# A change to a kernel

A Trainium2 kernel in Tile for eight cores. Each change is traced through the code before it is run; then its result is given, and at the end why.

## The reference

~~~python
import numpy as np
import jax
import jax.numpy as jnp
def _softmax(x, axis=-1):
    return jax.nn.softmax(x, axis=axis)
def _gelu(x):
    return jax.nn.gelu(x, approximate=True)
def _silu(x):
    return jax.nn.silu(x)
def _sigmoid(x):
    return jax.nn.sigmoid(x)
def _layernorm(x, axis=-1, eps=1e-05):
    m = jnp.mean(x, axis=axis, keepdims=True)
    v = jnp.var(x, axis=axis, keepdims=True)
    return (x - m) / jnp.sqrt(v + eps)
def _scatter_add(tgt, idx, src, axis=0):
    return tgt.at[idx].add(src)
def _segment_sum(src, seg, n):
    return jax.ops.segment_sum(src, seg, n)
kernel_name = 'mk_adj_preln_d2_adj_r2_8f6950'
def setup_float32(seed: int=0):
    np.random.seed(seed)
    _w = jnp.asarray
    def _rec_inputs():
        import jax
        import jax.numpy as jnp
        _gk = jax.random.key(0)
        x = -0.0005207 + 1.001 * jax.random.normal(jax.random.fold_in(_gk, 1), (2048, 128), jnp.float32)
        _a = jax.random.bernoulli(jax.random.fold_in(_gk, 2), 0.0078125, (2048, 2048))
        _af = _a.astype(jnp.float32)
        adj = _af
        return (x, adj)
    x, adj = _rec_inputs()
    def _L0_gnn_setup():
        import jax, jax.numpy as jnp
        import numpy as np
        N = 8192
        U = 128
        AVG_DEGREE = 32
        key = jax.random.key(0)
        kx, ka, kw = jax.random.split(key, 3)
        x = jax.random.normal(kx, (N, U), dtype=jnp.float32)
        adj = (jax.random.uniform(ka, (N, N)) < AVG_DEGREE / N).astype(jnp.float32)
        W = jax.random.normal(kw, (U, U), dtype=jnp.float32) * 0.05
        b = jnp.zeros((U,), dtype=jnp.float32)
        return {'x': x, 'adj': adj, 'W': W, 'b': b}
    _L0_gnn_all = _L0_gnn_setup()
    _L0_gnn_in = {k: v for k, v in _L0_gnn_all.items() if k in ('W', 'b')}
    del _L0_gnn_all
    def _L1_gnn_setup():
        import jax, jax.numpy as jnp
        import numpy as np
        N_NODE = 2048
        N_FEA_IN = 128
        N_FEA_OUT = 128
        key = jax.random.key(0)
        k_x, k_a, k_w, k_att = jax.random.split(key, 4)
        stdv_w = 1.0 / np.sqrt(N_FEA_OUT)
        stdv_a = 1.0 / np.sqrt(2 * N_FEA_OUT)
        X = jax.random.normal(k_x, (N_NODE, N_FEA_IN), dtype=jnp.float32)
        A = jax.random.uniform(k_a, (N_NODE, N_NODE), dtype=jnp.float32)
        W = jax.random.uniform(k_w, (N_FEA_IN, N_FEA_OUT), minval=-stdv_w, maxval=stdv_w, dtype=jnp.float32)
        a = jax.random.uniform(k_att, (1, 2 * N_FEA_OUT), minval=-stdv_a, maxval=stdv_a, dtype=jnp.float32)
        return {'X': X, 'A': A, 'W': W, 'a': a}
    _L1_gnn_all = _L1_gnn_setup()
    _L1_gnn_in = {k: v for k, v in _L1_gnn_all.items() if k in ('W', 'a')}
    del _L1_gnn_all
    return {'x': x, 'adj': adj, 'L0_gnn_W': _L0_gnn_in['W'], 'L0_gnn_b': _L0_gnn_in['b'], 'L1_gnn_W': _L1_gnn_in['W'], 'L1_gnn_a': _L1_gnn_in['a']}
def reference_float32(x, adj, L0_gnn_W, L0_gnn_b, L1_gnn_W, L1_gnn_a):
    import jax
    import jax.numpy as jnp
    def _L0_gnn_ref(x, adj, W, b):
        import jax, jax.numpy as jnp
        import numpy as np
        N = 8192
        U = 128
        AVG_DEGREE = 32
        adj = jax.lax.stop_gradient(adj)
        neigh1 = adj @ x
        x1 = jax.nn.swish(neigh1 @ W + b)
        neigh2 = adj @ x1
        x2 = jax.nn.swish(neigh2 @ W + b)
        return x2
    def _L1_gnn_ref(X, A, W, a):
        import jax, jax.numpy as jnp
        import numpy as np
        N_NODE = 2048
        N_FEA_IN = 128
        N_FEA_OUT = 128
        XW = jnp.matmul(X, W)
        f = W.shape[1]
        s_col = jnp.matmul(XW, a[0, :f])
        s_row = jnp.matmul(XW, a[0, f:])
        Z1 = jax.nn.leaky_relu(s_row[:, None] + s_col[None, :], negative_slope=0.01)
        den = jnp.exp(Z1)
        num = jnp.matmul(A, den)
        att = jnp.where(num != 0, den / jnp.where(num != 0, num, 1.0), 0.0)
        H = jnp.matmul(A, jnp.matmul(att, XW))
        return H
    h = jnp.maximum(_layernorm(x, axis=-1), 0.0)
    x = x + _L0_gnn_ref(h, adj, L0_gnn_W, L0_gnn_b)
    h = jnp.maximum(_layernorm(x, axis=-1), 0.0)
    x = x + _L1_gnn_ref(h, adj, L1_gnn_W, L1_gnn_a)
    return x
_drawn_inputs = setup_float32
def setup_float32(seed=0):
    import zlib
    import numpy as np
    out = dict(_drawn_inputs(seed))
    spreads = {'L0_gnn_b': (0.0, 0.1)}
    factors = {'L1_gnn_a': 6.568}
    for name, (base, spread) in spreads.items():
        noise = np.random.default_rng([zlib.crc32(name.encode()), seed]).standard_normal(out[name].shape)
        drawn = base * np.exp(spread * noise) if base else spread * noise
        out[name] = jnp.asarray(drawn.astype(out[name].dtype))
    for name, factor in factors.items():
        out[name] = (out[name] * factor).astype(out[name].dtype)
    return out
def setup_inputs():
    return {k: jnp.asarray(v).astype(jnp.bfloat16) for k, v in setup_float32(0).items()}
def reference(**inputs):
    out = reference_float32(**{k: v.astype(jnp.float32) for k, v in inputs.items()})
    return jax.tree.map(lambda v: v.astype(jnp.bfloat16), out)
~~~

## The kernel

This version passes the check below.

~~~python
from contextlib import ExitStack
import concourse.bass as bass
from concourse import mybir
from concourse.masks import make_identity
P = 128
R = 8
BF = mybir.dt.bfloat16
F32 = mybir.dt.float32
ACT = mybir.ActivationFunctionType
ALU = mybir.AluOpType
ENG = mybir.EngineType
AX = mybir.AxisListType
G = [list(range(8))]
CORES = ("core_a", "core_b", "hbm")
def input_shard_spec():
    return {"x": (CORES, None), "adj": (CORES, None)}
def kernel(tc, ins, outs):
    nc = tc.nc
    out = outs[0]
    with tc.sbuf_pool(name="main", bufs=1) as pool, tc.psum_pool(name="ps", bufs=1) as psp:
        def sb(shape, dt, name):
            return pool.tile(shape, dt, name=name)
        def rot(shape, dt, tag, bufs, name):
            return pool.tile(shape, dt, tag=tag, bufs=bufs, name=name)
        banks = {"tp": 2, "vy": 2, "num": 4}
        def ps(shape, dt, tag, name):
            return psp.tile(shape, dt, tag=tag, bufs=banks[tag], name=name)
        g1_all = [sb([P, R, P], BF, f"g1_all{a}") for a in range(2)]
        z1_cuts = [(0, 0, 64), (0, 64, P), (1, 0, 64), (1, 64, P)]
        z1_all = [sb([P, R, hi - lo], BF, f"z1_all{c}_{lo}") for c, lo, hi in z1_cuts]
        e_all = sb([P, R, 2], BF, "e_all")
        s_all = sb([P, R, 4], F32, "s_all")
        ebc_all = sb([P, R, 256], BF, "ebc_all")
        xw_all = sb([P, R, 2, P], BF, "xw_all")
        y0_all = sb([P, R, P], BF, "y0_all")
        y1_all = sb([P, 4, P], BF, "y1_all")
        y2_all = [sb([P, 4, 64], BF, f"y2_all{f}") for f in range(2)]
        o_cuts = [(0, 0, 32), (0, 32, 64), (1, 0, 32), (1, 32, 64)]
        o_all = [sb([hi - lo, R, 2, P], BF, f"o_all{h}_{lo}") for h, lo, hi in o_cuts]
        shared_a = [*g1_all, *z1_all, e_all, s_all, xw_all, ebc_all]
        shared_b = [y0_all, y1_all, *y2_all, *o_all]
        sem_of = {}
        def exchange(tiles, extra=0):
            return tc.collective(replica_groups=G, shared_outs=[t[:] for t in tiles], sems=len(tiles) + extra)
        with tc.manual_schedule(engines={ENG.PE, ENG.DVE, ENG.Activation, ENG.Pool, ENG.SP}), ExitStack() as phase:
            cc = phase.enter_context(exchange(shared_a, -1))
            sem_of.update((id(t), sem) for t, sem in zip(shared_a, cc.sems))
            def send(dst, src, sem, pat):
                return cc.remote_dma_broadcast_einops(dst[:], src, remote_sem=sem, repeat=pat)
            def gather(dst, src, pat, **sizes):
                gather_parts(dst, [(dst[:], src)], pat, **sizes)
            def gather_parts(tile, parts, pat, **sizes):
                sem = sem_of[id(tile)]
                inc = 0
                for dst, src in parts:
                    inc += cc.remote_dma_broadcast_einops(dst, src, remote_sem=sem, repeat=pat, sizes=sizes or None)
                cc.wait_inc(sem, inc, acquire=[tile[:]])
            nc.scalar.preload_act_table_set("silu_and_others")
            x_sb = sb([P, 2, P], BF, "x_sb")
            w0 = sb([P, P], BF, "w0")
            adj_v = ins["adj"][:, :].rearrange("(p a) k -> p a k", a=2)
            adj_sb = sb([P, 2, 2048], BF, "adj_sb")
            def load_adj(eng, c, lo, hi):
                eng.dma_start(out=adj_sb[:, c, lo:hi], in_=adj_v[:, c, lo:hi])
            nc.sync.dma_start(out=x_sb[:], in_=ins["x"][:, :].rearrange("(p a) f -> p a f", a=2))
            load_adj(nc.scalar, 0, 0, 512)
            load_adj(nc.sync, 0, 512, 1024)
            nc.scalar.dma_start(out=w0[:], in_=ins["L0_gnn_W"][:, :])
            load_adj(nc.sync, 0, 1024, 2048)
            load_adj(nc.scalar, 1, 0, 512)
            load_adj(nc.sync, 1, 512, 1024)
            load_adj(nc.scalar, 1, 1024, 1536)
            load_adj(nc.sync, 1, 1536, 2048)
            ident = sb([P, P], BF, "ident")
            make_identity(nc, ident[:])
            brow = sb([1, P], BF, "brow")
            nc.gpsimd.dma_start(out=brow[:], in_=ins["L0_gnn_b"][:].unsqueeze(0))
            junk_in = sb([P, 512], BF, "junk_in")
            nc.vector.memset(junk_in[:], 0.0)
            ones_row = sb([1, P], BF, "ones_row")
            nc.vector.memset(ones_row[:], 1.0)
            eps = sb([P, 1], F32, "eps")
            nc.vector.memset(eps[:], 1e-5)
            neg_half = sb([P, 2], F32, "neg_half")
            nc.vector.memset(neg_half[:], -0.5)
            tiny = sb([P, 1], F32, "tiny")
            nc.vector.memset(tiny[:], 1e-12)
            warm_n = [0]
            def warm(n):
                w = ps([P, 512], F32, "num", f"warm{warm_n[0]}")
                warm_n[0] += 1
                for _ in range(n):
                    nc.tensor.matmul(w[:], junk_in[:, :P], junk_in[:], start=True, stop=True)
            warm(5)
            class Norm:
                def __init__(self, src, tag):
                    self.src = src
                    self.st = [sb([P, 6], F32, f"st_{tag}{a}") for a in range(2)]
                    self.mv = sb([P, 2, 2], F32, f"mv_{tag}")
                    self.lv = sb([P, 2], F32, f"lv_{tag}")
                    self.rs = sb([P, 2], F32, f"rs_{tag}")
                    self.u = [sb([P, P], BF, f"u_{tag}{a}") for a in range(2)]
                def stats(self, a):
                    nc.vector.bn_stats(self.st[a][:], self.src[a])
                def aggr(self, a):
                    nc.vector.bn_aggr(self.mv[:, a, :], self.st[a][:])
                def center(self, a):
                    nc.vector.tensor_scalar(self.u[a][:], self.src[a], self.mv[:, a, 0:1], 0.0, ALU.subtract, ALU.max)
            n1 = Norm([x_sb[:, a, :] for a in range(2)], "l0")
            n1.stats(0)
            n1.stats(1)
            n1.aggr(0)
            n1.aggr(1)
            n1.center(0)
            nc.vector.tensor_scalar(n1.lv[:], n1.mv[:, :, 1], 1e-5, None, ALU.add)
            nc.gpsimd.tensor_tensor(n1.rs[:], n1.lv[:], neg_half[:], ALU.pow)
            n1.center(1)
            atq = [sb([P, 4, 2, P], BF, f"at{q}") for q in range(4)]
            at = [atq[n // 2][:, 2 * (n % 2):2 * (n % 2) + 2, :, :] for n in range(8)]
            def at_k(kt):
                return at[kt // 2][:, kt % 2, :, :].rearrange("p c i -> p (c i)")
            a_tp = {}
            def at_e(kt, i0, w):
                v = at[kt // 2][:, kt % 2, :, :].rearrange("p c (i e) -> p c e i", e=8)
                if w == 2 * P:
                    return [(0, v)]
                if w == 64:
                    return [(0, v[:, 1, 4:, :])]
                return [(0, v[:, 0, :, :]), (P, v[:, 1, :4, :])]
            def a_tp_mm(q, c, ns):
                src = adj_sb[:, c, q * 512:(q + 1) * 512].rearrange("i (r p a) -> i r a p", r=2, a=2)
                if (q, c) not in a_tp:
                    a_tp[q, c] = ps([P, 4, P], BF, "vy" if q > 1 and c else "num", f"tp{q}{c}")
                for n in ns:
                    nc.tensor.transpose(a_tp[q, c][:, n, :], src[:, n // 2, n % 2, :], ident[:])
            def a_evac(q, c, eng):
                if eng is nc.vector:
                    nc.vector.tensor_copy(atq[q][:, :, c, :], a_tp[q, c][:])
                else:
                    nc.scalar.activation(atq[q][:, :, c, :], a_tp[q, c][:], ACT.Copy)
            def a_transpose(q, c, eng):
                a_tp_mm(q, c, range(4))
                a_evac(q, c, eng)
            tph = [ps([P, P], BF, "tp", f"tph{a}") for a in range(2)]
            u1t = [sb([P, P], BF, f"u1t{a}") for a in range(2)]
            gp = [ps([P, P + 1], F32, "vy", f"gp{a}") for a in range(2)]
            g1 = [sb([P, P], BF, f"g1_{a}") for a in range(2)]
            a_tp_mm(0, 0, (0, 1))
            for a in range(2):
                nc.tensor.transpose(tph[a][:], n1.u[a][:], ident[:])
                nc.vector.tensor_copy(u1t[a][:], tph[a][:])
                a_tp_mm(0, 0, (2 + a,))
            a_evac(0, 0, nc.scalar)
            a_tp_mm(1, 0, (0,))
            nc.tensor.matmul(gp[0][:, :P], u1t[0][:], w0[:], start=True, stop=True)
            a_tp_mm(1, 0, (1,))
            nc.tensor.matmul(gp[1][:, :P], u1t[1][:], w0[:], start=True, stop=True)
            a_tp_mm(1, 0, (2, 3))
            bp = gp[1][:, P:]
            nc.tensor.matmul(bp, brow[:], ones_row[:, :1], start=True, stop=True)
            bf32 = sb([P, 1], F32, "bf32")
            nc.vector.tensor_scalar(g1[0][:], gp[0][:, :P], n1.rs[:, 0:1], None, ALU.mult)
            gather(g1_all[0], g1[0][:], "R p f -> S p R f")
            w1x = sb([P, P + 2], BF, "w1x")
            nc.vector.memset(w1x[:1, :1], 0.0)
            nc.scalar.activation(g1[1][:], gp[1][:, :P], ACT.Copy, scale=n1.rs[:, 1:2])
            gather(g1_all[1], g1[1][:], "R p f -> S p R f")
            a_evac(1, 0, nc.vector)
            nc.vector.tensor_copy(bf32[:], bp)
            nc.sync.dma_start(out=w1x[:, :P], in_=ins["L1_gnn_W"][:, :])
            a_bc = sb([P, 2, P], BF, "a_bc")
            nc.sync.dma_start(out=a_bc[:].rearrange("p t f -> p (t f)"), in_=ins["L1_gnn_a"][0, :].partition_broadcast(P))
            for q, c, eng in ((2, 0, nc.scalar), (3, 0, nc.vector), (0, 1, nc.scalar), (1, 1, nc.vector),
                              (2, 1, nc.vector), (3, 1, nc.scalar)):
                a_transpose(q, c, eng)
            junk_w = sb([P, P], BF, "junk_w")
            wcr = sb([P, 2], F32, "wcr")
            def fold(t):
                nc.vector.scalar_tensor_tensor(junk_w[:], w1x[:, :P], 1.0, a_bc[:, t, :], ALU.mult, ALU.mult,
                                               accum_out=wcr[:, t:t + 1])
            fold(0)
            athp = [sb([P, 4, 2, P], BF, f"athp{s}") for s in range(2)]
            packed = {}
            def pack_mm(s, c):
                src = adj_sb[:, c, :].rearrange("j (t n) -> j n t", n=16)
                packed[s, c] = ps([P, 4, P], BF, "num", f"tpp{s}{c}")
                for q in range(4):
                    nc.tensor.transpose(packed[s, c][:, q, :], src[:, 8 * s + 2 * q + 1, :], ident[:])
            def pack_evac(s, c, eng):
                dst = athp[s][:].rearrange("p q h (w c i) -> p q (h w) c i", w=2, c=2)[:, :, :, c, :]
                tp = packed[s, c][:].rearrange("p q (g i) -> p q g i", g=4)
                if eng is nc.vector:
                    nc.vector.tensor_copy(dst, tp)
                else:
                    nc.scalar.activation(dst, tp, ACT.Copy)
            vt = [ps([P, P], F32, "tp", f"vt{c}") for c in range(2)]
            zp = [ps([P, P], F32, "vy", f"zp{c}") for c in range(2)]
            x1t = [sb([P, P], BF, f"x1t{c}") for c in range(2)]
            z1 = [sb([P, P], BF, f"z1_{c}") for c in range(2)]
            def layer1(c, kts):
                for kt in kts:
                    nc.tensor.matmul(vt[c][:], g1_all[kt % 2][:, kt // 2, :], at[kt // 2][:, kt % 2, c, :],
                                     start=kt == 0, stop=kt == 15)
            def project1(c):
                nc.tensor.matmul(zp[c][:], x1t[c][:], w0[:], start=True, stop=True)
                for t, (zc, lo, hi) in zip(z1_all, z1_cuts):
                    if zc == c:
                        nc.vector.tensor_copy(z1[c][:, lo:hi], zp[c][:, lo:hi])
                        gather(t, z1[c][:, lo:hi], "R p f -> S p R f")
            layer1(0, range(0, 16, 2))
            layer1(1, [0, 2])
            layer1(0, range(1, 16, 2))
            nc.scalar.activation(x1t[0][:], vt[0][:], ACT.Silu, bias=bf32[:])
            layer1(1, [4, 6, 8, 10, 12, 14, 1, 3, 5, 7, 9])
            project1(0)
            fold(1)
            nc.vector.tensor_scalar(w1x[:, P:P + 1], wcr[:, 0:1], 0.99, None, ALU.mult)
            nc.vector.tensor_copy(w1x[:, P + 1:P + 2], wcr[:, 1:2])
            layer1(1, [11, 13, 15])
            nc.scalar.activation(x1t[1][:], vt[1][:], ACT.Silu, bias=bf32[:])
            for c in range(2):
                pack_mm(0, c)
                pack_evac(0, c, nc.scalar)
            project1(1)
            v2 = [ps([P, P], F32, "tp", f"v2_{c}") for c in range(2)]
            for c in range(2):
                nc.tensor.matmul(v2[c][:], ones_row[:], brow[:], start=True, stop=False, skip_group_check=True)
            def spread(dst, col):
                nc.tensor.matmul(dst, col.to_broadcast([P, P]), ident[:], start=True, stop=True)
            wbp = ps([P, 2, P], F32, "num", "wbp")
            for t in range(2):
                spread(wbp[:, t, :], w1x[:, P + t:P + t + 1])
            wb = sb([P, 2, P], BF, "wb")
            nc.scalar.activation(wb[:], wbp[:], ACT.Copy)
            def layer2(n, c):
                a, lo, hi = z1_cuts[n]
                for r in range(R):
                    nc.tensor.matmul(v2[c][:, lo:hi], at[r][:, a, c, :], z1_all[n][:, r, :], start=False,
                                     stop=(a == 1 and r == R - 1), skip_group_check=True)
            for n, c in ((0, 0), (0, 1), (1, 0), (1, 1), (2, 0), (3, 0), (2, 1), (3, 1)):
                layer2(n, c)
            x2 = [sb([P, P], F32, f"x2_{a}") for a in range(2)]
            xr = [sb([P, P], F32, f"xr_{a}") for a in range(2)]
            n2 = Norm([t[:] for t in xr], "l1")
            def add_x(a):
                nc.vector.tensor_tensor(xr[a][:], x2[a][:], x_sb[:, a, :], ALU.add)
            for a in range(2):
                nc.scalar.activation(x2[a][:], v2[a][:], ACT.Silu)
            nc.scalar.preload_act_table_set("natural_log_exp_and_others")
            warm(2)
            for c in range(2):
                pack_mm(1, c)
            add_x(0)
            n2.stats(0)
            add_x(1)
            n2.aggr(0)
            n2.stats(1)
            n2.center(0)
            n2.aggr(1)
            n2.center(1)
            nc.scalar.activation(n2.lv[:], n2.mv[:, :, 1], ACT.Ln, bias=eps[:])
            nc.scalar.activation(n2.rs[:], n2.lv[:], ACT.Exp, scale=-0.5)
            rs2, u2 = n2.rs, n2.u
            xres = [sb([P, P], F32, f"xres{h}") for h in range(2)]
            for h, lo, hi in o_cuts:
                for a in range(2):
                    p0 = 2 * lo + a * (hi - lo)
                    nc.sync.dma_start(out=xres[h][p0:p0 + hi - lo, :], in_=xr[a][64 * h + lo:64 * h + hi, :])
            tp2 = [ps([P, P], BF, "tp", f"tp2_{a}") for a in range(2)]
            u2t = [sb([P, P], BF, f"u2t{a}") for a in range(2)]
            cr = sb([P, 2, 2], F32, "cr")
            z = sb([P, 2], F32, "z")
            for a in range(2):
                nc.tensor.transpose(tp2[a][:], u2[a][:], ident[:])
            for t in range(2):
                for a in range(2):
                    junk_cr = sb([P, P], BF, f"junk_cr{t}{a}")
                    nc.vector.scalar_tensor_tensor(junk_cr[:], u2[a][:], 1.0, wb[:, t, :], ALU.mult, ALU.mult,
                                                   accum_out=cr[:, t, a:a + 1])
            nc.vector.tensor_tensor(z[:], cr[:, 1, :], rs2[:], ALU.mult)
            nc.vector.tensor_copy(u2t[0][:], tp2[0][:])
            nc.vector.tensor_copy(u2t[1][:], tp2[1][:])
            warm(2)
            e_own = sb([P, 2], BF, "e_own")
            for a in range(2):
                nc.scalar.activation(e_own[:, a:a + 1], cr[:, 0, a:a + 1], ACT.Exp, scale=rs2[:, a:a + 1])
            gather(e_all, e_own[:], "R p i -> S p R i")
            s_own = sb([P, 4], F32, "s_own")
            nc.scalar.activation(s_own[:, 0:2], z[:], ACT.Exp)
            nc.scalar.activation(s_own[:, 2:4], z[:], ACT.Exp, scale=0.01)
            gather(s_all, s_own[:], "R p i -> S p R i")
            sr_own = sb([P, 2], BF, "sr_own")
            nc.scalar.activation(sr_own[:], z[:], ACT.Exp, scale=0.99)
            xwp = ps([P, 2, P], F32, "tp", "xwp")
            for c in range(2):
                pack_evac(1, c, nc.vector)
            for a in range(2):
                nc.tensor.matmul(xwp[:, a, :], u2t[a][:], w1x[:, :P], start=True, stop=True)
            xw = sb([P, 2, P], BF, "xw")
            for a in range(2):
                nc.scalar.activation(xw[:, a, :], xwp[:, a, :], ACT.Copy, scale=rs2[:, a:a + 1])
            xw_inc = send(xw_all, xw[:], sem_of[id(xw_all)], "R p a f -> S p R a f")
            ebc0 = sb([P, 512], BF, "ebc0")
            eb0 = ps([P, 256], F32, "vy", "eb0")
            eb = ps([P, 512], F32, "tp", "eb")
            for a in range(2):
                spread(eb0[:, a * P:a * P + P], e_all[:, 0, a:a + 1])
            for n in range(4):
                spread(eb[:, n * P:n * P + P], e_all[:, n // 2, n % 2:n % 2 + 1])
            for h in range(2):
                nc.scalar.activation(ebc0[:, h * 256:h * 256 + 256], eb[:, h * 256:h * 256 + 256], ACT.Copy)
            ep = ps([P, 2, P], F32, "num", "ep")
            for a in range(2):
                spread(ep[:, a, :], e_own[:, a:a + 1])
            ebc_own = sb([P, 2, P], BF, "ebc_own")
            nc.scalar.activation(ebc_own[:], ep[:], ACT.Copy)
            xw_inc += send(ebc_all, ebc_own[:].rearrange("p a i -> p (a i)"), sem_of[id(xw_all)], "R p i -> S p R i")
            cc.wait_inc(sem_of[id(xw_all)], xw_inc, acquire=[xw_all[:], ebc_all[:]])
            rp = ps([P, 2, P], F32, "num", "rp")
            for a in range(2):
                nc.tensor.matmul(rp[:, a, :], sr_own[:, a:a + 1].to_broadcast([P, P]), ident[:].rearrange("p (i e) -> p e i", e=8),
                                 start=True, stop=True)
            sr = sb([P, 256], BF, "sr")
            nc.scalar.activation(sr[:], rp[:].rearrange("p a i -> p (a i)"), ACT.Copy)
            ebc = [ebc0[:]] + [ebc_all[:, 2 * c:2 * c + 2, :].rearrange("p r i -> p (r i)") for c in range(1, 4)]
            ath = [sb([P, 2, P], BF, f"ath{n}") for n in range(8)]
            for n in range(8):
                for h, lo, hi in o_cuts:
                    nc.gpsimd.tensor_copy(ath[n][:, h, 2 * lo:2 * hi].rearrange("p (c i) -> p c i", c=2),
                                          at[n][:, 0, :, 64 * h + lo:64 * h + hi])
            dts = [[sb([P, 512], BF, f"d{c}_{k}") for k in range(16)] for c in range(4)]
            def make_d(c, kts):
                for kt in kts:
                    make_d_part(c, kt, ebc[c], 0, 512)
            def make_d_part(c, kt, e, lo, hi):
                r, a = kt // 2, kt % 2
                nc.vector.tensor_scalar(dts[c][kt][:, lo:hi], e[:, lo:hi], s_all[:, r, a:a + 1], s_all[:, r, 2 + a:3 + a],
                                        ALU.mult, ALU.max)
            e_f32 = sb([P, R, 2], F32, "e_f32")
            dns = {}
            def make_dn(r):
                dns[r] = rot([P, 2, 256], BF, "dn", 3, f"dn{r}")
                for a in range(2):
                    nc.vector.tensor_scalar(dns[r][:, a, :], sr[:], e_f32[:, r, a:a + 1], 1.0, ALU.mult, ALU.max)
            nums = {}
            atts = {}
            def full(r):
                return r, (0, 1), 0, 256
            def part(r, h, js=(0, 1)):
                return r, js, (0, 192)[h], (192, 64)[h]
            padded = {}
            part7 = [part(7, 0, (a,)) for a in range(2)]
            last = [part(7, 1, (a,)) for a in range(2)]
            for u in (part(6, 0), *part7, part(6, 1), *last):
                r, js, i0, w = u
                t = sb([P, len(js), 256 - i0 // P * P], BF, f"pad{r}_{i0}_{js[0]}")
                padded[u] = t
                z0 = 0 if i0 else w
                nc.gpsimd.memset(t[:, :, z0:z0 + 64], 0.0)
            def num_tile(u):
                r, js, i0, w = u
                nums[u] = ps([P, len(js), w], F32, "num", f"num{r}_{i0}_{js[0]}")
            def num_mm(u, kt):
                r, js, i0, w = u
                for n, a in enumerate(js):
                    j0 = (r % 2) * 256 + a * P
                    for off, cols in at_e(kt, i0, w):
                        dst = nums[u][:, n, off:off + cols.shape[-1] * cols.shape[-2] * (2 if w == 2 * P else 1)]
                        nc.tensor.matmul(dst, dts[r // 2][kt][:, j0:j0 + P], cols,
                                         start=(kt == 0 and n == 0 and off == 0), stop=kt == 15, skip_group_check=True)
            def make_rc(u):
                r, js, i0, w = u
                t = f"{len(js)}x{w}"
                lg = rot([P, len(js), w], F32, f"lg{t}", 2, f"lg{r}_{i0}_{js[0]}")
                nc.scalar.activation(lg[:], nums[u][:], ACT.Ln, bias=tiny[:])
                rc = rot([P, len(js), w], BF, f"rc{t}", 3, f"rc{r}_{i0}_{js[0]}")
                nc.scalar.activation(rc[:], lg[:], ACT.Exp, scale=-1.0)
                nums[u] = rc
            def make_att(u):
                r, js, i0, w = u
                if u in padded:
                    atts[u] = padded[u]
                else:
                    atts[u] = rot([P, len(js), w], BF, f"att{len(js)}x{w}", 3, f"att{r}_{i0}_{js[0]}")
                dst = atts[u][:, :, i0 % P:i0 % P + w]
                nc.vector.tensor_tensor(dst, dns[r][:, js[0]:js[-1] + 1, i0:i0 + w], nums[u][:], ALU.mult)
            def y_mm(u):
                r, js, i0, w = u
                t = atts[u]
                for n, a in enumerate(js):
                    for c2 in range(2):
                        if i0 < (c2 + 1) * P and i0 + w > c2 * P:
                            off = c2 * P - i0 // P * P
                            nc.tensor.matmul(yps[c2][:], t[:, n, off:off + P], xw_all[:, r, a, :],
                                             start=(r == 0 and a == 0), stop=(r == 7 and a == 1), skip_group_check=True)
            num_tile(full(0))
            num_tile(full(1))
            for h in range(2):
                for kt in range(2):
                    make_d_part(0, kt, eb0 if (h, kt) == (0, 0) else ebc0, h * 256, h * 256 + 256)
            make_d(0, range(2, 16))
            for r in range(2):
                for kt in range(2):
                    num_mm(full(r), kt)
            for kt in range(2, 16):
                for r in range(2):
                    num_mm(full(r), kt)
            deg = sb([P, 8], F32, "deg")
            def degree(q):
                for c in range(2):
                    junk = rot([P, 512], BF, "junk", 2, f"junk{q}{c}")
                    nc.scalar.activation(junk[:], adj_sb[:, c, q * 512:(q + 1) * 512], ACT.Copy, accum_out=deg[:, c * 4 + q:c * 4 + q + 1])
            degree(0)
            degree(1)
            yps = [ps([P, P], F32, "vy", f"yp{c2}") for c2 in range(2)]
            def num_unit(u):
                num_tile(u)
                for kt in range(16):
                    num_mm(u, kt)
            def finish(u):
                make_rc(u)
                make_att(u)
                y_mm(u)
            make_d(1, range(16))
            nc.vector.tensor_copy(e_f32[:], e_all[:])
            num_unit(full(2))
            make_dn(0)
            finish(full(0))
            make_dn(1)
            finish(full(1))
            degree(2)
            make_d(2, range(8))
            num_unit(full(3))
            make_dn(2)
            finish(full(2))
            degree(3)
            phase.close()
            cc = phase.enter_context(exchange(shared_b))
            sem_of.update((id(t), sem) for t, sem in zip(shared_b, cc.sems))
            make_d(2, range(8, 16))
            num_unit(full(4))
            make_dn(3)
            finish(full(3))
            make_d(3, range(8))
            num_unit(full(5))
            make_dn(4)
            finish(full(4))
            make_d(3, range(8, 16))
            degs = sb([P, 2], F32, "degs")
            nc.vector.reduce_sum(degs[:], deg[:].rearrange("p (c q) -> p c q", c=2), axis=AX.X)
            ysc = sb([P, 2], F32, "ysc")
            ysc0 = sb([P, 2], F32, "ysc0")
            nc.vector.scalar_tensor_tensor(ysc0[:], degs[:], 0.0, s_own[:, 2:4], ALU.is_gt, ALU.mult)
            for e, n in [*((e, 16) for e in range(7)), (7, 8), (71, 8)]:
                p0 = 16 * (e % 8) + 8 * (e // 64)
                nc.sync.dma_start(out=ysc[p0:p0 + n, :], in_=ysc0[bass.ds(e, n, step=8), :])
            num_unit(part(6, 0))
            make_dn(5)
            finish(full(5))
            make_dn(6)
            make_dn(7)
            num_unit(part7[0])
            make_rc(part(6, 0))
            make_att(part(6, 0))
            num_unit(part7[1])
            y_mm(part(6, 0))
            make_rc(part7[0])
            make_att(part7[0])
            num_unit(part(6, 1))
            make_rc(part7[1])
            make_att(part7[1])
            y_mm(part7[0])
            num_tile(last[0])
            num_mm(last[0], 0)
            y_mm(part7[1])
            for kt in range(1, 16):
                num_mm(last[0], kt)
            y_own = [sb([P, P], BF, f"y_own{a}") for a in range(2)]
            nc.vector.tensor_scalar(y_own[0][:], yps[0][:], ysc[:, 0:1], None, ALU.mult)
            gather(y0_all, y_own[0][:], "R (e i) f -> S (i e) R f", e=8)
            nc.vector.tensor_scalar(y_own[1][:64, :], yps[1][:64, :], ysc[:64, 1:2], None, ALU.mult)
            y_pat = "R (q i) f -> S (R i) q f"
            gather(y1_all, y_own[1][:64, :], y_pat, q=4)
            num_unit(last[1])
            make_rc(part(6, 1))
            make_att(part(6, 1))
            y_mm(part(6, 1))
            hp = [ps([P, P], F32, "tp", f"hp{h}") for h in range(2)]
            def h_first(h):
                for r in range(R):
                    nc.tensor.matmul(hp[h][:], ath[r][:, h, :], y0_all[:, r, :], start=r == 0, stop=False, skip_group_check=True)
            def h_mid(h, qs):
                for q in qs:
                    nc.tensor.matmul(hp[h][:], athp[0][:, q, h, :], y1_all[:, q, :], start=False, stop=False,
                                     skip_group_check=True)
            def h_last(h):
                for f in range(2):
                    for q in range(4):
                        nc.tensor.matmul(hp[h][:, 64 * f:64 * f + 64], athp[1][:, q, h, :], y2_all[f][:, q, :], start=False,
                                         stop=q == 3, skip_group_check=True)
            for u in last:
                make_rc(u)
                make_att(u)
            y_mm(last[0])
            warm(1)
            y_mm(last[1])
            for f in range(2):
                nc.scalar.activation(y_own[1][64:, 64 * f:64 * f + 64], yps[1][64:, 64 * f:64 * f + 64], ACT.Copy,
                                     scale=ysc[64:, 1:2])
                gather(y2_all[f], y_own[1][64:, 64 * f:64 * f + 64], y_pat, q=4)
            h_first(0)
            h_first(1)
            h_mid(0, range(4))
            h_mid(1, range(2))
            o_own = [sb([P, P], BF, f"o_own{h}") for h in range(2)]
            h_last(0)
            h_mid(1, range(2, 4))
            h_last(1)
            ov = out[:, :].rearrange("(r p a) f -> p r a f", r=R, p=P)
            n = 0
            for h in range(2):
                nc.vector.tensor_tensor(o_own[h][:], hp[h][:], xres[h][:], ALU.add)
                for t, (ch, lo, hi) in zip(o_all, o_cuts):
                    if ch != h:
                        continue
                    gather(t, o_own[h][2 * lo:2 * hi, :], "R (a p) f -> S p R a f", a=2)
                    eng = nc.sync
                    n += 1
                    eng.dma_start(out=ov[64 * h + lo:64 * h + hi], in_=t[:])
~~~

## The check

Each version is built for the chip and then run in the instruction-level simulator with its race detector on. The run must end, and the outputs must be finite and agree with the reference within bounds. A version can fail by a data race, a semaphore race, a deadlock, NaN or inf, wrong values, a read of memory that it has not written, or a refusal by the build. The simulator fills memory that was never written with NaN and refuses most reads of bytes that still belong to an earlier tile. Tile gives a tile its slot at its first write; tiles of one tag take their slots in the order in which the code first writes them, while other ready work may be reordered; a deadlock over slots is found when the kernel is built.

## Change 1, to the kernel above

~~~diff
--- before.py
+++ after.py
@@ -35,7 +35,7 @@
         y0_all = sb([P, R, P], BF, "y0_all")
         y1_all = sb([P, 4, P], BF, "y1_all")
         y2_all = [sb([P, 4, 64], BF, f"y2_all{f}") for f in range(2)]
-        o_cuts = [(0, 0, 32), (0, 32, 64), (1, 0, 32), (1, 32, 64)]
+        o_cuts = [(0, 0, 24), (0, 24, 64), (1, 0, 40), (1, 40, 64)]
         o_all = [sb([hi - lo, R, 2, P], BF, f"o_all{h}_{lo}") for h, lo, hi in o_cuts]
         shared_a = [*g1_all, *z1_all, e_all, s_all, xw_all, ebc_all]
         shared_b = [y0_all, y1_all, *y2_all, *o_all]
~~~

### Trace

1. The single hunk changes `o_cuts` from four 32-wide cuts to `(0,0,24)`, `(0,24,64)`, `(1,0,40)`, `(1,40,64)`. It reaches:
   - the `o_all` tile shapes
   - the `xres` DMAs
   - the `ath` column copies
   - the final `gather` and the store to `ov`

   The number of tiles stays four, so `shared_b` and its semaphore count stay. No PSUM tag or bank changes.

2. Space. Each `o_all` tile holds R*2*P bf16 values per partition, 8*2*128*2 = 4096 bytes, before and after. Only the partition counts move, to 24, 40, 40 and 24. Nothing grows.

3. `xres`, with `p0 = 2 * lo + a * (hi - lo)`.
   - h=0, first cut: a=0 writes rows 0:24 and a=1 writes 24:48.
   - h=0, second cut: p0=48 gives 48:88, then 88:128.
   - h=1: 0:40, 40:80, then 80:104, 104:128.

   All 128 rows of each tile are written once. These are DMAs between SBUF rows with contiguous last dims, and the sources `xr[a][64*h+lo:64*h+hi]` have matching lengths. No row stays unwritten.

4. `ath`: `ath[n][:, h, 2 * lo:2 * hi].rearrange("p (c i) -> p c i", c=2)` from `at[n][:, 0, :, 64 * h + lo:64 * h + hi]`.
   - Cut (0,0,24): 48 destination columns, 2 by 24, source 2 by 24.
   - Cut (0,24,64): columns 48:128, 2 by 40.

   Shapes agree, and both sides are SBUF on GpSimd, whose ban concerns PSUM. The column order of `ath[n][:, 0, :]` becomes c0 i0..23, c1 i0..23, c0 i24..63, c1 i24..63. `xres[0]` has the same order.

5. Final gather. `o_own[h][2*lo:2*hi, :]` with `"R (a p) f -> S p R a f", a=2` takes 48 rows as a=2, p=24 into a 24-partition tile; the 80-row slice gives p=40. The store `ov[64*h+lo:64*h+hi]` has 24 or 40 rows and the two cuts cover 0:64 per half. The increment is summed from the returned value and waited by `cc.wait_inc`, so no constant depends on 32. The body of `remote_dma_broadcast_einops` is not printed; the Trainium skill states no rule that asks a DMA for 32 partitions, and does allow other counts with fewer engines.

6. Does every operand that feeds `hp[h]` follow the new column order? `h_first` uses `ath[r][:, h, :]`, but `h_mid` and `h_last` use `athp[0][:, q, h, :]` and `athp[1][:, q, h, :]`. Those are written by `pack_evac`:
   `dst = athp[s][:].rearrange("p q h (w c i) -> p q (h w) c i", w=2, c=2)[:, :, :, c, :]`.
   Here 128 = 2*2*32, so i is 32 whatever `o_cuts` says. The source is split by `"p q (g i) -> p q g i", g=4`, again four groups of 32. For h=0 the order stays c0 i0..31, c1 i0..31, c0 i32..63, c1 i32..63.

7. Comparing columns for h=0:
   - Columns 0..23: both are c0 i0..23, equal.
   - Column 24: `ath` has c1 i0, `athp` has c0 i24.
   - Column 40: `ath` has c1 i16, `athp` has c1 i8.
   - Column 64: `ath` has c0 i40, `athp` has c0 i32.
   - Column 90: `ath` has c1 i26, `athp` has c0 i58.
   - Columns 96..127: both are c1 i32..63, equal.

   Columns 24..95, 72 of 128, disagree. For h=1, columns 0..31 and 104..127 agree, and 32..103, again 72, disagree.

8. Consequence. A stationary column becomes an output row of the matmul (`lhsT.T @ rhs`, as the Trainium skill states for TensorE). So row 24 of `hp[0]` adds the `y0_all` sum of one node to the `y1_all` and `y2_all` sums of another node, then adds `xres[0]` of the first. The y1/y2 share covers half of the nodes in the second A product. Adjacency rows differ from node to node, and attention factors vary with the enlarged `L1_gnn_a`, so these are other numbers, not rounding. 144 of 256 output rows per core carry them. All are finite.

9. Could something earlier refuse or race? The bytes of `athp`, `ath` and `xres` are all written before use, and the dependencies are on the same tiles as before. PSUM groups and start flags are untouched. No ordering or unwritten read appears.

10. Weighing: the mixed rows arise on every schedule, since `pack_evac` keeps blocks of 32 while `ath`, `xres` and the output follow 24/40. The lesser risk is a hidden partition rule in the remote DMA helper. The forecast is a run that ends with finite but wrong output.

Verdict before the run: it gives wrong values (chance of passing: 3 in 100).

### Result

The version gave wrong values.

~~~text
AssertionError: relative error 1.825386e-01 > 2e-2
assert 0.18253863038943458 < 0.02
~~~

## Trying a fix

Steps 6 to 8 hold the fault: the finite 1.825386e-01 against 2e-2 fits their 144 mixed rows of 256. The repair must make `pack_evac` place `athp` columns by `o_cuts`, the order that `ath`, `xres` and the output already share.

~~~diff
--- before.py
+++ after.py
@@ -188,10 +188,12 @@
                     nc.tensor.transpose(packed[s, c][:, q, :], src[:, 8 * s + 2 * q + 1, :], ident[:])
             def pack_evac(s, c, eng):
-                dst = athp[s][:].rearrange("p q h (w c i) -> p q (h w) c i", w=2, c=2)[:, :, :, c, :]
-                tp = packed[s, c][:].rearrange("p q (g i) -> p q g i", g=4)
-                if eng is nc.vector:
-                    nc.vector.tensor_copy(dst, tp)
-                else:
-                    nc.scalar.activation(dst, tp, ACT.Copy)
+                for h, lo, hi in o_cuts:
+                    p0 = 2 * lo + c * (hi - lo)
+                    dst = athp[s][:, :, h, p0:p0 + hi - lo]
+                    tp = packed[s, c][:, :, 64 * h + lo:64 * h + hi]
+                    if eng is nc.vector:
+                        nc.vector.tensor_copy(dst, tp)
+                    else:
+                        nc.scalar.activation(dst, tp, ACT.Copy)
             vt = [ps([P, P], F32, "tp", f"vt{c}") for c in range(2)]
             zp = [ps([P, P], F32, "vy", f"zp{c}") for c in range(2)]
~~~

Each `pack_evac` call now makes four copies, of 24, 40, 40 and 24 columns. The calls for c=0 and c=1 together fill all 128 columns of each half once, in the order of `ath`. No tile, bank or semaphore count is added, and one engine still reads each PSUM tile. The copies are more numerous but touch disjoint bytes. The remaining risk is a second mismatch hidden by the first; no other printed layout of output nodes assumes 32, so a pass is likely. Chance of passing: 95 in 100.

The patched version passed the check.

The pass confirms that bringing `pack_evac` into the `o_cuts` order ends the wrong values; the patched version was not run on a chip. This cures the fault, since every operand of `hp[h]` now puts the same node in the same column. The unequal cuts stay whole. What it gives up is the single copy per `pack_evac` call, which becomes four, so the kernel makes 16 of these copies in place of 4.

## Why change 1 failed

The rule comes from the code: all matmuls accumulating into `hp[h]` must put the same node in the same stationary column, since a stationary column becomes an output row.

In the first kernel nothing tied `pack_evac` to `o_cuts`. The two orders agreed only because all four cuts were 32 wide.

A chip would compute the same mixed sums, by the code; not run there.

The trace in hindsight. The forecast was right. Step 6 decided it, by asking whether every operand of `hp[h]` follows the new order; the sample columns of step 7 and both of its counts of 72 hold when recounted. Step 5 rested on the unprinted body of `remote_dma_broadcast_einops`. The patched version keeps the 24- and 40-partition tiles and passes, so the doubt about a hidden 32-partition rule is settled for the build and the simulator. The absence of an earlier fault in step 9 agrees with the message, which is the final value comparison.

To carry over. When a cut table sets the column order of one matmul operand, check each other operand accumulating into the same PSUM tile for an order hard-wired to the old cut width, as the 32 implied by `w=2, c=2` in `pack_evac` was.
